# A change to a kernel

A Trainium2 kernel in Tile. Each change is traced through the code before it is run; then its result is given, and at the end why.

## The inputs

From the reference program:

~~~python
kernel_name = 'mk_xattn_ffn_d4_seqx_r4_756ab0'
~~~

The reference program's inputs, by name, type and shape:

~~~text
x: float32 [16, 256, 256]
ctx_2048: float32 [16, 256, 512]
itok_Bx1_68_817: int32 [16, 1]
mask_BxS2_if0: int32 [16, 256]
mask_BxS2_ik0: int32 [16, 256]
mask_BxS2_fk1: float32 [16, 256]
L0_xattn_b: float32 [256]
L0_ffn_router_w: float32 [256, 8]
L0_ffn_w1: float32 [8, 256, 1024]
L0_ffn_w2: float32 [8, 1024, 256]
L0_ffn_bias: float32 [1, 1, 256]
L1_xattn_W_in: float32 [256, 256]
L1_xattn_b_in: float32 [256]
L1_xattn_g_res: float32 [256]
L1_xattn_g_init: float32 [512]
L1_ffn_gate_w: float32 [8, 256]
L1_ffn_w_gate: float32 [8, 256, 352]
L1_ffn_w_up: float32 [8, 256, 352]
L1_ffn_w_down: float32 [8, 352, 256]
L1_ffn_sw_gate: float32 [256, 352]
L1_ffn_sw_up: float32 [256, 352]
L1_ffn_sw_down: float32 [352, 256]
L1_ffn_shared_gate_w: float32 [1, 256]
L2_xattn_b: float32 [1]
L2_ffn_n1_w: float32 [256]
L2_ffn_n2_w: float32 [256]
L2_ffn_wq: float32 [256, 256]
L2_ffn_wk: float32 [256, 256]
L2_ffn_wv: float32 [256, 256]
L2_ffn_wo: float32 [256, 256]
L2_ffn_qn_w: float32 [16]
L2_ffn_kn_w: float32 [16]
L2_ffn_gate_w: float32 [4, 256]
L2_ffn_e0_up: float32 [512, 256]
L2_ffn_e0_down: float32 [256, 512]
L2_ffn_e1_w1: float32 [512, 256]
L2_ffn_e1_w2: float32 [512, 256]
L2_ffn_e1_down: float32 [256, 512]
L2_ffn_e2_l1: float32 [512, 256]
L2_ffn_e2_l2: float32 [512, 512]
L2_ffn_e2_l3: float32 [512, 512]
L2_ffn_e2_l4: float32 [256, 512]
L2_ffn_e3_down: float32 [256, 256]
L2_ffn_e3_up: float32 [512, 256]
L2_ffn_e3_out: float32 [256, 512]
L3_xattn_W_src: float32 [512, 512]
L3_xattn_b_src: float32 [512]
L3_xattn_W_tgt: float32 [256, 256]
L3_xattn_b_tgt: float32 [256]
L3_xattn_W_out: float32 [256, 512]
L3_xattn_b_out: float32 [256]
L3_ffn_weight: float32 [256, 256]
L3_ffn_bias: float32 [256]
~~~

## The kernel

This version passes the check below. Parts that the changes do not touch are left out, as marked.

~~~python
import math
from contextlib import ExitStack
import concourse.bass as bass
import concourse.tile as tile
from concourse import mybir, bass_isa
from concourse.masks import make_identity
from concourse._compat import with_exitstack
F32 = mybir.dt.float32
BF16 = mybir.dt.bfloat16
I32 = mybir.dt.int32
U32 = mybir.dt.uint32
AF = mybir.ActivationFunctionType
ALU = mybir.AluOpType
AX = mybir.AxisListType
PSUM = bass.MemoryType.PSUM
DRAM = bass.MemoryType.DRAM
P = 128
B, S, D = 16, 256, 256
NT = B * 2
# ... lines 20 to 25 stand in the diff
@with_exitstack
def tile_kernel(ctx: ExitStack, tc: tile.TileContext, a, out):
    nc = tc.nc
    V, A, G, T = nc.vector, nc.scalar, nc.gpsimd, nc.tensor
    dma = nc.sync.dma_start
    const = ctx.enter_context(tc.tile_pool(name="const", bufs=1))
    aw = ctx.enter_context(tc.tile_pool(name="aw", bufs=2))
    sm = ctx.enter_context(tc.tile_pool(name="sm", bufs=4))
    ps = {}
    def psums(stack, name, mm, tr, acc):
        for k, n in (("mm", mm), ("tr", tr), ("acc", acc)):
            ps[k] = stack.enter_context(tc.tile_pool(name=f"{name}_{k}", bufs=n, space=PSUM))
    def pmm():
        return ps["mm"].tile([P, 512], F32, name="pmm", tag="pmm")
    def ptr():
        return ps["tr"].tile([P, 512], F32, name="ptr", tag="ptr")
    def pacc():
        return ps["acc"].tile([P, 512], F32, name="pacc", tag="pacc")
    def ct(shape, name, dt=F32):
        return const.tile(shape, dt, name=name, tag=name)
    def small(n, name, dt=F32, bufs=4):
        return sm.tile([P, n], dt, name=name, tag=name, bufs=bufs)
    ident = ct([P, P], "ident")
# ... lines 49 to 51 left out
    ones_bf = ct([P, P], "ones_bf", BF16)
# ... lines 53 to 58 left out
    for c in range(2):
        for j in range(4):
            for k in range(3):
                G.affine_select(
                    selw[:, c, :], selw[:, c, :], [[0, P]], ALU.not_equal, 1.0,
                    base=-(32 * j + 2 * k + c), channel_multiplier=1,
# ... lines 65 to 68 left out
    iota = ct([P, 256], "iota")
    G.iota(iota, [[1, 256]], base=0, channel_multiplier=0, allow_small_or_imprecise_dtypes=True)
    desc = ct([P, 8], "desc")
    G.iota(desc, [[-1, 8]], base=8, channel_multiplier=0, allow_small_or_imprecise_dtypes=True)
    def row_bc(ap, n, name, pool=const):
        t = pool.tile([P, n], F32, name=name, tag=name)
        dma(t, ap.unsqueeze(0).to_broadcast([P, n]))
        return t
    def col(ap, c, name, pool=const):
        t = pool.tile([P, c], F32, name=name, tag=name)
# ... lines 79 to 84 stand in the diff
        turn[0] ^= 1
        if turn[0] if on is None else on is V:
            if scale is None:
                V.tensor_copy(dst, src)
            else:
                V.tensor_scalar(dst, src, scale, None, ALU.mult)
        else:
            if scale is None:
                A.copy(dst, src)
            else:
                A.activation(dst, src, AF.Copy, scale=scale)
    def rsqrt(dst, src, mul, add, n):
        t = small(n, f"rsq{n}")
        G.tensor_scalar(t, src, mul, add, ALU.mult, ALU.add)
        G.tensor_tensor(dst, t, neghalf[:, :n], ALU.pow)
    def ln_stats(b, premul=1.0):
        mv = sm.tile([P, 2, 2], F32, name="mv", tag="mv")
# ... lines 102 to 108 left out
    def normed(dst, b, t, mv, r, split=None):
        src = xs[b][:, t, :]
        if split:
            src = src.rearrange("p (h d) -> p h d", d=split)
        V.tensor_scalar(dst, src, mv[:, t, 0:1], r[:, t : t + 1], ALU.subtract, ALU.mult)
# ... lines 114 to 120 left out
    def transposed(dst, src, scale=None, on=None):
        p = ptr().rearrange("p (c t) -> p c t", c=2)
        for c in range(2):
            for t in range(2):
                T.transpose(p[:, c, t * P : (t + 1) * P], src[:, t, c * P : (c + 1) * P], ident)
        if scale is None:
            evac(dst, p, on=on)
        else:
            for c in range(2):
                evac(dst[:, c, :], p[:, c, :], scale[:, c : c + 1])
# ... lines 131 to 134 left out
            return pool.tile([P, 512], F32, name="big", tag="big", bufs=bufs)
        return tile_
    def score_max(cp, t, QT, KT, n, put, mask=None, causal=False):
# ... lines 138 to 142 left out
        for i in range(2):
            c = 2 * cp + i
            for j in range(4):
                rows = slice(32 * j, 32 * j + n)
# ... lines 147 to 152 left out
    def probs(cp, kc, QT, KT, n, bias, scale, minus=None, mask=None, causal=False):
# ... lines 154 to 158 left out
        for i in range(2):
            c = 2 * cp + i
            if minus is not None:
                for j in range(4):
                    rows = slice(32 * j, 32 * j + 32)
                    T.matmul(sc[j][:, i, :], lhsT=sel[rows, i, :], rhs=minus[rows, :], start=True, stop=False)
            for j in range(4):
                rows = slice(32 * j, 32 * j + n)
# ... lines 167 to 184 left out
    def heads_transposed(dst, src, h0, on=None):
# ... lines 186 to 188 left out
        evac(dst, p, on=on)
# ... lines 190 to 258 left out
    def top2(pr, n, E, ohs, ms):
        cand = sm.tile([P, n, E], F32, name=f"cand{n}", tag=f"cand{n}", bufs=2)
        cm = small(n, f"cm{n}", bufs=2)
        dbc = desc[:, 8 - E :].unsqueeze(1).to_broadcast([P, n, E])
        for k in range(2):
            V.tensor_reduce(ms[k], pr, AX.X, ALU.max)
            V.tensor_tensor(cand, pr, ms[k].unsqueeze(2).to_broadcast([P, n, E]), ALU.is_equal)
            V.tensor_tensor(cand, cand, dbc, ALU.mult)
            V.tensor_reduce(cm, cand, AX.X, ALU.max)
            V.tensor_tensor(ohs[k], cand, cm.unsqueeze(2).to_broadcast([P, n, E]), ALU.is_equal)
            if k == 0:
                V.tensor_scalar(cand, ohs[0], -2.0, None, ALU.mult)
                V.tensor_tensor(pr, pr, cand, ALU.add)
    def at_work(b):
        return 0 <= b < B
    def do(f, b, *more):
        if at_work(b):
            f(b, *more)
# ... lines 277 to 280 left out
    with ExitStack() as l01:
        c01 = l01.enter_context(tc.tile_pool(name="c01", bufs=1))
        dram = l01.enter_context(tc.tile_pool(name="dram", bufs=1, space=DRAM))
        xe = [dram.tile([8 * CAP, D], F32, name=f"xe{k}", tag=f"xe{k}") for k in range(2)]
        ye = [dram.tile([8 * CAP + 1, D], F32, name=f"ye{k}", tag=f"ye{k}") for k in range(2)]
        def t01(shape, name, dt=F32):
            return c01.tile(shape, dt, name=name, tag=name)
        idx4 = [t01([P, 8, 2], f"idx{g}", U32) for g in range(B // 4)]
        wk4 = [t01([P, 2, 8], f"wk{g}") for g in range(B // 4)]
        def idx(b, t, k):
            return idx4[b // 4][:, 2 * (b % 4) + t, k : k + 1]
# ... lines 292 to 298 stand in the diff
            ring[0] = rings(at[0], 10)
            psums(l0, "ps0", 6, 1, 1)
            l0.enter_context(tc.manual_schedule(engines={mybir.EngineType.PE}))
            bk = c0.tile([B, S], F32, name="bk")
            dma(bk, a["L0_b"].unsqueeze(0).to_broadcast([B, S]))
            lens_i = c0.tile([B, 1], I32, name="lens_i")
            dma(lens_i, a["itok"])
            lens = c0.tile([B, 1], F32, name="lens")
            V.tensor_copy(lens, lens_i)
            bias = c0.tile([B, S], F32, name="bias")
            V.tensor_scalar(bias, iota[:B], lens, -1.0e12, ALU.is_ge, ALU.mult)
            V.tensor_tensor(bias, bias, bk, ALU.add)
            biasd = dram.tile([B, S], F32, name="biasd", tag="biasd")
# ... lines 312 to 322 stand in the diff
            V.memset(zero, 0.0)
            for k in range(2):
                for i in range(4):
                    dma(xe[k][i * 1024 : (i + 1) * 1024, :].rearrange("(p r) d -> p (r d)", p=P), zero)
                dma(ye[k][8 * CAP :, :], zero[0:1, :D])
            qpads = []
            for i in range(4):
                q = c0.tile([P, 16, 32], F32, name=f"qpad{i}")
                V.memset(q, 0.0)
                V.memset(q[:, :, 16], 1.0)
                qpads.append(q)
            kpads, vpads = [], []
            for i in range(3):
                k = c0.tile([P, 4, S], F32, name=f"kpad{i}")
                V.memset(k, 1.0)
                kpads.append(k)
# ... lines 339 to 344 stand in the diff
            def prepare(b):
                dma(xs[b], a["x"][b].rearrange("(t p) d -> p t d", p=P))
                val = load_v(b)
                KT = KTs[b] = kpads[b % 3]
                for j in range(4):
                    dma(
                        KT[32 * j : 32 * j + 16, :, :],
                        a["ctxT"][b, :D, :].rearrange("(c j i) k -> j i c k", j=4, i=16)[j],
                    )
                    dma(KT[32 * j + 16 : 32 * j + 17, :, :], biasd[b : b + 1, :].unsqueeze(1).to_broadcast([1, 4, S]))
                va = vas[b] = vpads[b % 3]
                G.tensor_copy(va[:, :, :, :16], val.rearrange("p k (h d) -> p k h d", d=16))
                mv, r = ln_stats(b, 16.0)
# ... lines 358 to 380 left out
            def back(b, t):
                p = ptr()
                for c in range(4):
                    T.transpose(p[:, c * P : (c + 1) * P], oTs[b][:, c, t * P : (t + 1) * P], ident)
                o = at[0].tile([P, D], F32, name="o", tag="o", bufs=3)
                normalized(t, p.rearrange("p (h d) -> p h d", d=32), o.rearrange("p (h d) -> p h d", d=16))
                G.tensor_tensor(xs[b][:, t, :], xs[b][:, t, :], o, ALU.add)
                if t == 1:
                    mv, r = ln_stats(b)
# ... lines 390 to 395 stand in the diff
            def router(b):
                g = b // 4
                if b % 4 == 0:
                    lgs[g] = sm.tile([P, 8, 8], F32, name="lg0", tag="lg0", bufs=2)
                p = ptr()
# ... lines 401 to 407 left out
                if b % 4 == 3:
                    pr = sm.tile([P, 8, 8], F32, name="pr0", tag="pr0", bufs=2)
# ... lines 410 to 412 left out
            def slots(g):
                oh = lgs.pop(g)
# ... lines 415 to 423 left out
                pos = sm.tile([P, 16, 8], F32, name="pos", tag="pos", bufs=2)
# ... lines 425 to 427 left out
                slot = small(16, "slot", bufs=2)
# ... lines 429 to 432 left out
                first = small(16, "first", bufs=2)
# ... lines 434 to 437 left out
                for b in range(4 * g, 4 * g + 4):
                    for t in range(2):
                        for k in range(2):
                            G.indirect_dma_start(
                                out=xe[k], out_offset=bass.IndirectOffsetOnAxis(ap=idx(b, t, k), axis=0),
                                in_=xns[b][:, t, :], in_offset=None,
                                bounds_check=8 * CAP - 1, oob_is_err=False,
                            )
            prepare(0)
            for t in range(2):
# ... lines 448 to 453 stand in the diff
                        do(back, b - 1, 0)
                    if u == 1:
                        do(queries, b + 2, 0, QTs)
                    if u == 2:
# ... lines 458 to 465 left out
                    if u == 2:
                        do(queries, b + 1, 0, QMs)
                    do(values, b, u)
# ... lines 469 to 475 stand in the diff
                dma(w1, a["w1"][e].rearrange("(c p) f -> p c f", p=P))
                w2 = w0p.tile([P, 8, D], F32, name="w2", tag="w2")
                dma(w2, a["w2"][e].rearrange("(c p) d -> p c d", p=P))
                for k in range(2):
# ... lines 480 to 482 left out
                    for c in range(2):
                        p = ptr()
# ... lines 485 to 487 left out
                    hT = []
                    for f in range(8):
# ... lines 490 to 493 left out
                        A.activation(h, p, AF.Gelu_apprx_tanh)
                        hT.append(h)
                    yo = e0.tile([P, 4, D], F32, name="yo", tag="yo")
                    for s in range(4):
                        p = pacc()
                        for f in range(8):
# ... lines 500 to 571 stand in the diff
                        G.indirect_dma_start(
                            out=y, out_offset=None, in_=ye[k],
# ... lines 574 to 676 stand in the diff
        t = pool.tile([P, k, n1 - n0], F32, name=name, tag=tag or name, bufs=bufs)
        dma(t, a[name][:, n0:n1].rearrange("(c p) n -> p c n", p=P))
        return t
    with ExitStack() as l2:
        c2 = l2.enter_context(tc.tile_pool(name="c2", bufs=1))
        def t2(shape, name, dt=F32):
            return c2.tile(shape, dt, name=name, tag=name)
        dram2 = l2.enter_context(tc.tile_pool(name="dram2", bufs=1, space=DRAM))
        xfd = [dram2.tile([P, 2, S], F32, name=f"xfd{b}", tag=f"xfd{b}") for b in range(B)]
        lg = t2([P, NT, 4], "lg2")
        e0u, e0d = weight(c2, "e0_upT", D, 0, 512), weight(c2, "e0_downT", 512, M, D)
        with ExitStack() as l2a:
            ca = l2a.enter_context(tc.tile_pool(name="ca", bufs=1))
            wp = at[0] = l2a.enter_context(tc.tile_pool(name="at2", bufs=2))
# ... lines 691 to 727 left out
            for i in range(3):
                v = ta([P, 2, 16, 32], f"vpad2{i}")
                G.memset(v, 1.0)
                vpads.append(v)
            kmi = ta([NT, P], "kmi", I32)
            dma(kmi, a["kmask"].rearrange("b (t p) -> (b t) p", p=P))
            kmf = ta([NT, P], "kmf")
            V.tensor_scalar(kmf, kmi, -1.0, 1.0, ALU.mult, ALU.add)
            p = ptr()
            T.transpose(p[:, :NT], kmf, ident[:NT, :NT])
            kcol = ta([P, NT], "kcol")
            V.tensor_scalar(kcol, p[:, :NT], -MASKED, b0, ALU.mult, ALU.add)
# ... lines 740 to 747 stand in the diff
                mb = wp.tile([P, S], BF16, name="mb", tag="mb")
                G.tensor_scalar(mb, mi, 1.0, MASKED, ALU.subtract, ALU.mult)
                mv, r = ln_stats(b, 32.0)
                xns[b] = aw.tile([P, 2, D], F32, name="xn", tag="xn", bufs=3)
                for t in range(2):
                    normed(xns[b][:, t, :], b, t, mv, r)
                QT = wp.tile([P, 2, S], F32, name="QTx", tag="QTx")
                uT = wp.tile([P, 2, S], F32, name="uT", tag="uT")
                X[b] = Heads32(b, QT, KT, val, mb, lambda kc: kcol[:, 2 * b + kc : 2 * b + kc + 1], 1.0, b0, uT)
# ... lines 757 to 765 left out
            def prepare(b):
                mv, r = ln_stats(b)
                rr = rms_of_normed(mv, r, 1.1920929e-07)
                hhs[b] = wp.tile([P, 2, D], F32, name="hh", tag="hh")
                s2 = small(2, "s2")
# ... lines 771 to 773 left out
                hTs[b] = wp.tile([P, 2, S], F32, name="hT", tag="hT", bufs=1)
                KTs[b] = wp.tile([P, 4, S], F32, name="KT", tag="KT", bufs=3)
# ... lines 776 to 783 left out
            def project(b, t):
                tok = slice(t * P, (t + 1) * P)
# ... lines 786 to 798 left out
                ss = small(32, "ss32")
# ... lines 800 to 808 left out
            def heads(b, t):
                tok = slice(t * P, (t + 1) * P)
# ... lines 811 to 846 left out
            def out_project(b):
                mv, r = stats.pop(b)
                xn = wp.tile([P, 2, D], F32, name="xc", tag="xc")
# ... lines 850 to 852 left out
                ss = small(2, "ss")
# ... lines 854 to 860 left out
                V.tensor_tensor(xn[:, :, M:], xn[:, :, M:], p[:, :, : D - M], ALU.add)
                for t in range(2):
                    G.tensor_tensor(xs[b][:, t, :], xs[b][:, t, :], xn[:, t, :], ALU.add)
                    A.activation(hh[:, t, :], xn[:, t, :], AF.Square, accum_out=ss[:, t : t + 1])
                r2 = small(2, "r2")
                rsqrt(r2, ss, 1.0 / D, 1.1920929e-07, 2)
# ... lines 867 to 873 stand in the diff
                p, xf = ptr(), xfs.pop(b)
                for t in range(2):
                    for c in range(2):
                        T.matmul(
                            p[:, 4 * t : 4 * t + 4], lhsT=xf[:, c, t * P : (t + 1) * P], rhs=gw2[:, c, :],
                            start=(c == 0), stop=(c == 1),
                        )
                V.tensor_scalar(
                    lg[:, 2 * b : 2 * b + 2, :], p[:, :8].rearrange("p (t e) -> p t e", t=2), FMAX, -FMAX, ALU.min, ALU.max
                )
# ... lines 884 to 930 left out
        wp = l2.enter_context(tc.tile_pool(name="wp2", bufs=2))
# ... lines 932 to 941 left out
        pr = t2([P, NT, 4], "pr2")
        oh = t2([P, 2, NT, 4], "oh2")
        m12 = t2([P, 2, NT], "m122")
# ... lines 945 to 947 left out
        msum = t2([P, NT], "msum2")
# ... lines 949 to 972 left out
        def down(w, hs, e, tb):
            for s in range(4):
# ... lines 975 to 978 left out
                xt = xs[i // 2][:, i % 2, M:]
                V.scalar_tensor_tensor(xt, p[:, : D - M], wts[:, i, e : e + 1], xt, ALU.mult, ALU.add)
        with tc.manual_schedule(engines={mybir.EngineType.PE}):
# ... lines 982 to 989 left out
            ):
                for tb in range(0, 8, 2):
                    xf = [[xfT[:, c, i * 512 : (i + 1) * 512] for c in range(2)] for i in (tb, tb + 1)]
# ... lines 993 to 998 left out
    with ExitStack() as l3:
        c3 = l3.enter_context(tc.tile_pool(name="c3", bufs=1))
        wp = at[0] = l3.enter_context(tc.tile_pool(name="wp3", bufs=2))
        ring[0] = rings(at[0], 10)
        def t3(shape, name, dt=F32):
# ... lines 1004 to 1040 left out
        V.tensor_reduce(wmax, wf, AX.XY, ALU.max, apply_absolute_value=True)
# ... lines 1042 to 1046 left out
        X, tTs, cTs, mrbs, xns = {}, {}, {}, {}, {}
# ... lines 1048 to 1055 left out
            xns[b] = aw.tile([P, 2, D], F32, name="xn", tag="xn", bufs=3)
# ... lines 1057 to 1182 left out
    for name, of, swapped in _INS:
# ... lines 1184 to 1192 left out
~~~

## The check

Each version is built for the chip and then run in the instruction-level simulator with its race detector on. The run must end, and the outputs must be finite and agree with the reference within bounds. A version can fail by a data race, a semaphore race, a deadlock, NaN or inf, wrong values, a read of memory that it has not written, or a refusal by the build. The simulator fills memory that was never written with NaN and refuses most reads of bytes that still belong to an earlier tile. Tile gives a tile its slot at its first write; tiles of one tag take their slots in the order in which the code first writes them, while other ready work may be reordered; a deadlock over slots is found when the kernel is built.

## Change 1, to the kernel above

~~~diff
--- before.py
+++ after.py
@@ -20,6 +20,8 @@
 CAP = B * S // 8
 BIG = 3.0e38
 FMAX = 3.4028234663852886e38
+BLK = 256
+NBLK = (2 * B * S + 8 * (BLK - 1)) // BLK
 MASKED = 2.0 ** 100
 ATTN_SCALE3 = 1.0 / math.sqrt(32.0)
 SSM_EPS = 0.001
@@ -79,6 +81,18 @@
         with nc.allow_non_contiguous_dma(reason="a vector of parameters"):
             dma(t, ap.rearrange("(c p) -> p c", p=P))
         return t
+    keep = ctx.enter_context(tc.tile_pool(name="keep", bufs=1, space=DRAM))
+    xslots = keep.tile([NBLK * BLK, D], F32, name="xslots")
+    yslots = keep.tile([NBLK * BLK, D], F32, name="yslots")
+    idx1 = ct([P, 2, NT], "idx1", U32)
+    wk1 = ct([P, 2, NT], "wk1")
+    steps1 = ct([P, B], "steps1")
+    G.iota(steps1, [[BLK, B]], base=0, channel_multiplier=0, allow_small_or_imprecise_dtypes=True)
+    before = ct([P, P], "before")
+    V.memset(before, 1.0)
+    G.affine_select(before, before, [[1, P]], ALU.is_gt, 0.0, base=0, channel_multiplier=-1)
+    ones = ct([P, P], "ones")
+    V.memset(ones, 1.0)
     xs = [ct([P, 2, D], f"x{b}") for b in range(B)]
     turn = [0]
     def evac(dst, src, scale=None, on=None):
@@ -292,7 +306,7 @@
         def wk(b, t, k):
             return wk4[b // 4][:, k, 2 * (b % 4) + t : 2 * (b % 4) + t + 1]
         w0 = l01.enter_context(ExitStack())
-        w0p = w0.enter_context(tc.tile_pool(name="w0p", bufs=2))
+        w0p = w0.enter_context(tc.tile_pool(name="w0p", bufs=2, side="right"))
         with ExitStack() as l0:
             c0 = l0.enter_context(tc.tile_pool(name="c0", bufs=1))
             at[0] = l0.enter_context(tc.tile_pool(name="at0", bufs=2))
@@ -312,11 +326,6 @@
             dma(biasd, bias)
             rw = c0.tile([P, 2, 8], F32, name="rw")
             dma(rw, a["router_w"].rearrange("(c p) e -> p c e", p=P))
-            before = c0.tile([P, P], F32, name="before")
-            V.memset(before, 1.0)
-            G.affine_select(before, before, [[1, P]], ALU.is_gt, 0.0, base=0, channel_multiplier=-1)
-            ones = c0.tile([P, P], F32, name="ones")
-            V.memset(ones, 1.0)
             eoff = c0.tile([P, 8], F32, name="eoff")
             G.iota(eoff, [[CAP, 8]], base=0, channel_multiplier=0, allow_small_or_imprecise_dtypes=True)
             zero = c0.tile([P, 2048], F32, name="zero")
@@ -339,6 +348,7 @@
                 v = c0.tile([P, 2, 16, 32], F32, name=f"vpad{i}")
                 G.memset(v, 1.0)
                 vpads.append(v)
+            bias0 = row_bc(a["L0_bias"].rearrange("o q d -> (o q d)"), D, "bias0", c0)
             carry = [c0.tile([P, 16], F32, name="carry0")]
             V.memset(carry[0], 0.0)
             KTs, vas, qps, QTs, QMs, oTs, Os, pTs, xns, xnTs, lgs = ({} for _ in range(11))
@@ -390,6 +400,7 @@
                     xns[b] = at[0].tile([P, 2, D], F32, name="xn0", tag="xn0", bufs=8)
                     for tt in range(2):
                         normed(xns[b][:, tt, :], b, tt, mv, r)
+                        G.tensor_tensor(xs[b][:, tt, :], xs[b][:, tt, :], bias0, ALU.add)
             def turned(b):
                 xnTs[b] = aw.tile([P, 2, S], F32, name="xnT", tag="xnT")
                 transposed(xnTs[b], xns[b], on=A)
@@ -448,6 +459,9 @@
                 queries(0, t, QTs)
             for b in range(-1, B + 1):
                 do(prepare, b + 2)
+                if 3 < b < 4 + (NBLK * BLK + 1023) // 1024:
+                    rows = xslots[(b - 4) * 1024 : min((b - 3) * 1024, NBLK * BLK), :]
+                    dma(rows.rearrange("(p r) d -> p (r d)", p=P), zero[:, : rows.shape[0] * 2])
                 for u in range(4):
                     do(exps, b, u)
                     if u == 0:
@@ -469,7 +483,96 @@
                 do(router, b - 1)
                 do(queries, b + 1, 1, QMs)
             slots(3)
-        psums(l01, "ps1", 4, 2, 2)
+        c1 = l01.enter_context(tc.tile_pool(name="c1", bufs=1))
+        wpE = l01.enter_context(ExitStack())
+        wp = wpE.enter_context(tc.tile_pool(name="wpE", bufs=2))
+        def t1(shape, name, dt=F32):
+            return c1.tile(shape, dt, name=name, tag=name)
+        g_init = row_bc(a["g_init"][:D], D, "g_init", c1)
+        b_in = row_bc(a["b_in"], D, "b_in", c1)
+        g_res = col(a["g_res"], 2, "g_res", c1)
+        w_in = t1([P, 2, D], "w_in")
+        dma(w_in, a["W_inT"].rearrange("(c p) e -> p c e", p=P))
+        gw = t1([P, 2, 9], "gw")
+        with nc.allow_non_contiguous_dma(reason="a column of parameters"):
+            dma(gw[:, :, :8], a["L1_gate_wT"].rearrange("(c p) e -> p c e", p=P))
+            dma(gw[:, :, 8:], a["shared_gate_wT"].rearrange("(c p) e -> p c e", p=P))
+        iop = t1([P, 2], "iop")
+        G.iota(iop, [[P, 2]], base=0, channel_multiplier=1, allow_small_or_imprecise_dtypes=True)
+        tri = t1([P, 2, S], "tri")
+        V.memset(tri, 1.0)
+        decay = t1([P, 2, S], "decay")
+        V.memset(decay, 0.0)
+        for c in range(2):
+            G.affine_select(tri[:, c, :], tri[:, c, :], [[1, S]], ALU.is_ge, 0.0, base=-P * c, channel_multiplier=-1)
+            for k in range(14):
+                G.affine_select(
+                    decay[:, c, :], decay[:, c, :], [[1, S]], ALU.not_equal,
+                    math.exp(-SSM_EPS) * (-math.expm1(-SSM_EPS)) ** k, base=-P * c - k, channel_multiplier=-1,
+                )
+        marked = t1([P, 2, B], "marked")
+        plug = t1([P, 2, B], "plug")
+        ends = t1([P, 2, B], "ends")
+        def cumulated(dst, src):
+            for lc in range(2):
+                p = pacc()
+                for c in range(lc + 1):
+                    T.matmul(p[:, :B], lhsT=tri[:, c, lc * P : (lc + 1) * P], rhs=src[:, c, :], start=(c == 0), stop=(c == lc))
+                V.tensor_scalar(dst[:, lc, :], p[:, :B], -1.0, None, ALU.add)
+        def patch_ends():
+            pl_i = t1([B, S], "pl_i", I32)
+            dma(pl_i, a["plens"])
+            pl = t1([B, S], "pl")
+            V.tensor_copy(pl, pl_i)
+            plT = t1([P, 2, B], "plT")
+            for c in range(2):
+                p = ptr()
+                T.transpose(p[:, :B], pl[:, c * P : (c + 1) * P], ident[:B, :B])
+                V.tensor_copy(plT[:, c, :], p[:, :B])
+            cumulated(ends, plT)
+            wrap = t1([P, 2, B], "wrap")
+            V.tensor_scalar(wrap, ends, 0.0, float(S), ALU.is_lt, ALU.mult)
+            V.tensor_tensor(ends, ends, wrap, ALU.add)
+        def mark(b):
+            p = pacc()
+            hit = wp.tile([P, 2, S], BF16, name="hit", tag="hit")
+            for c in range(2):
+                V.tensor_scalar(hit[:, c, :], iota, ends[:, c, b : b + 1], None, ALU.is_equal)
+            for lc in range(2):
+                for c in range(2):
+                    T.matmul(p[:, lc : lc + 1], lhsT=hit[:, c, lc * P : (lc + 1) * P], rhs=ones_bf[:, :1], start=(c == 0), stop=(c == 1))
+            V.tensor_scalar(marked[:, :, b], p[:, 0:2], 1.0, None, ALU.min)
+        def plugs():
+            cumulated(plug, marked)
+            V.tensor_scalar(plug, plug, 0.0, float(S - 1), ALU.max, ALU.min)
+        deps, takes, hs1, hT1, xnT1 = {}, {}, {}, {}, {}
+        def patches(b):
+            cx = wp.tile([P, 2, 512], F32, name="cx", tag="cx")
+            dma(cx, a["ctx"][b].rearrange("(c p) d -> p c d", p=P))
+            ss = small(2, "ss")
+            u = wp.tile([P, 2, D], F32, name="u", tag="u")
+            for c in range(2):
+                junk = wp.tile([P, 512], F32, name="junk", tag="junk", bufs=1)
+                A.activation(junk, cx[:, c, :], AF.Square, accum_out=ss[:, c : c + 1])
+            rp = small(2, "rp")
+            rsqrt(rp, ss, 1.0 / 512.0, 1e-5, 2)
+            for c in range(2):
+                V.scalar_tensor_tensor(u[:, c, :], cx[:, c, :D], rp[:, c : c + 1], g_init, ALU.mult, ALU.mult)
+            dep = deps[b] = wp.tile([P, 2, D], F32, name="dep", tag="dep", bufs=4)
+            p = pmm().rearrange("p (c d) -> p c d", c=2)
+            for lc in range(2):
+                for c in range(lc + 1):
+                    T.matmul(p[:, lc, :], lhsT=decay[:, c, lc * P : (lc + 1) * P], rhs=u[:, c, :], start=(c == 0), stop=(c == lc))
+            V.tensor_tensor(dep, p, b_in.unsqueeze(1).to_broadcast([P, 2, D]), ALU.add)
+            p = ptr()
+            for lc in range(2):
+                T.transpose(p[:, lc * P : (lc + 1) * P], plug[:, lc, b : b + 1].to_broadcast([P, P]), ident)
+            take = takes[b] = wp.tile([P, 2, S], F32, name="take", tag="take", bufs=4)
+            for c in range(2):
+                V.tensor_scalar(take[:, c, :], p[:, :S], iop[:, c : c + 1], None, ALU.is_equal)
+        psE = l01.enter_context(ExitStack())
+        psums(psE, "ps1", 4, 2, 2)
+        patch_ends()
         with tc.tile_pool(name="e0", bufs=2) as e0:
             for e in range(8):
                 w1 = w0p.tile([P, 2, 1024], F32, name="w1", tag="w1")
@@ -500,72 +603,21 @@
                             T.matmul(p[:, :D], lhsT=hT[f][:, s * P : (s + 1) * P], rhs=w2[:, f, :], start=(f == 0), stop=(f == 7))
                         V.tensor_copy(yo[:, s, :], p[:, :D])
                     dma(ye[k][e * CAP : (e + 1) * CAP, :].rearrange("(s p) d -> p s d", p=P), yo)
+                for b in range(4 * e, min(4 * e + 4, B)):
+                    mark(b)
+                if e == 4:
+                    plugs()
+                if e > 5:
+                    patches(e - 6)
+        psE.close()
         w0.close()
         with ExitStack() as l1:
-            c1 = l1.enter_context(tc.tile_pool(name="c1", bufs=1))
-            w1p = l1.enter_context(tc.tile_pool(name="w1p", bufs=2))
-            wp = l1.enter_context(tc.tile_pool(name="wp", bufs=2))
-            def t1(shape, name, dt=F32):
-                return c1.tile(shape, dt, name=name, tag=name)
-            bias0 = row_bc(a["L0_bias"].rearrange("o q d -> (o q d)"), D, "bias0", c1)
-            b_in = row_bc(a["b_in"], D, "b_in", c1)
-            g_init = row_bc(a["g_init"][:D], D, "g_init", c1)
-            g_res = col(a["g_res"], 2, "g_res", c1)
-            w_in = t1([P, 2, D], "w_in")
-            dma(w_in, a["W_inT"].rearrange("(c p) e -> p c e", p=P))
-            gw = t1([P, 2, 9], "gw")
-            with nc.allow_non_contiguous_dma(reason="a column of parameters"):
-                dma(gw[:, :, :8], a["L1_gate_wT"].rearrange("(c p) e -> p c e", p=P))
-                dma(gw[:, :, 8:], a["shared_gate_wT"].rearrange("(c p) e -> p c e", p=P))
-            iop = t1([P, 2], "iop")
-            G.iota(iop, [[P, 2]], base=0, channel_multiplier=1, allow_small_or_imprecise_dtypes=True)
-            tri = t1([P, 2, S], "tri")
-            V.memset(tri, 1.0)
-            decay = t1([P, 2, S], "decay")
-            V.memset(decay, 0.0)
-            for c in range(2):
-                G.affine_select(tri[:, c, :], tri[:, c, :], [[1, S]], ALU.is_ge, 0.0, base=-P * c, channel_multiplier=-1)
-                for k in range(14):
-                    G.affine_select(
-                        decay[:, c, :], decay[:, c, :], [[1, S]], ALU.not_equal,
-                        math.exp(-SSM_EPS) * (-math.expm1(-SSM_EPS)) ** k, base=-P * c - k, channel_multiplier=-1,
-                    )
-            pl_i = t1([B, S], "pl_i", I32)
-            dma(pl_i, a["plens"])
-            pl = t1([B, S], "pl")
-            V.tensor_copy(pl, pl_i)
-            plT = t1([P, 2, B], "plT")
-            for c in range(2):
-                p = ptr()
-                T.transpose(p[:, :B], pl[:, c * P : (c + 1) * P], ident[:B, :B])
-                V.tensor_copy(plT[:, c, :], p[:, :B])
-            def cumulated(dst, src):
-                for lc in range(2):
-                    p = pacc()
-                    for c in range(lc + 1):
-                        T.matmul(p[:, :B], lhsT=tri[:, c, lc * P : (lc + 1) * P], rhs=src[:, c, :], start=(c == 0), stop=(c == lc))
-                    V.tensor_scalar(dst[:, lc, :], p[:, :B], -1.0, None, ALU.add)
-            ends = t1([P, 2, B], "ends")
-            cumulated(ends, plT)
-            wrap = t1([P, 2, B], "wrap")
-            V.tensor_scalar(wrap, ends, 0.0, float(S), ALU.is_lt, ALU.mult)
-            V.tensor_tensor(ends, ends, wrap, ALU.add)
-            marked = t1([P, 2, B], "marked")
-            for b in range(B):
-                p = pacc()
-                hit = wp.tile([P, 2, S], BF16, name="hit", tag="hit")
-                for c in range(2):
-                    V.tensor_scalar(hit[:, c, :], iota, ends[:, c, b : b + 1], None, ALU.is_equal)
-                for lc in range(2):
-                    for c in range(2):
-                        T.matmul(p[:, lc : lc + 1], lhsT=hit[:, c, lc * P : (lc + 1) * P], rhs=ones_bf[:, :1], start=(c == 0), stop=(c == 1))
-                V.tensor_scalar(marked[:, :, b], p[:, 0:2], 1.0, None, ALU.min)
-            plug = t1([P, 2, B], "plug")
-            cumulated(plug, marked)
-            V.tensor_scalar(plug, plug, 0.0, float(S - 1), ALU.max, ALU.min)
-            xT = t1([P, 2, B * S], "xT")
+            xnS = l1.enter_context(ExitStack())
+            xnp = xnS.enter_context(tc.tile_pool(name="xnp", bufs=1, side="right"))
+            xn1 = [xnp.tile([P, 2, D], F32, name=f"xn1{b}", tag=f"xn1{b}") for b in range(B)]
+            xTd = [dram.tile([P, 2, S], F32, name=f"xTd{b}", tag=f"xTd{b}") for b in range(B)]
             lg = t1([P, NT, 9], "lg")
-            for b in range(B):
+            def gather(b):
                 for t in range(2):
                     for k in range(2):
                         y = wp.tile([P, D], F32, name=f"y{k}", tag=f"y{k}", bufs=2)
@@ -574,103 +626,234 @@
                             in_offset=bass.IndirectOffsetOnAxis(ap=idx(b, t, k), axis=0),
                         )
                         V.scalar_tensor_tensor(xs[b][:, t, :], y, wk(b, t, k), xs[b][:, t, :], ALU.mult, ALU.add)
-                    G.tensor_tensor(xs[b][:, t, :], xs[b][:, t, :], bias0, ALU.add)
-                cx = wp.tile([P, 2, 512], F32, name="cx", tag="cx")
-                dma(cx, a["ctx"][b].rearrange("(c p) d -> p c d", p=P))
-                ss = small(2, "ss")
-                u = wp.tile([P, 2, D], F32, name="u", tag="u")
-                for c in range(2):
-                    junk = wp.tile([P, 512], F32, name="junk", tag="junk", bufs=1)
-                    A.activation(junk, cx[:, c, :], AF.Square, accum_out=ss[:, c : c + 1])
-                rp = small(2, "rp")
-                rsqrt(rp, ss, 1.0 / 512.0, 1e-5, 2)
-                for c in range(2):
-                    V.scalar_tensor_tensor(u[:, c, :], cx[:, c, :D], rp[:, c : c + 1], g_init, ALU.mult, ALU.mult)
-                dep = wp.tile([P, 2, D], F32, name="dep", tag="dep")
-                p = pmm().rearrange("p (c d) -> p c d", c=2)
-                for lc in range(2):
-                    for c in range(lc + 1):
-                        T.matmul(p[:, lc, :], lhsT=decay[:, c, lc * P : (lc + 1) * P], rhs=u[:, c, :], start=(c == 0), stop=(c == lc))
-                evac(dep, p)
-                p = ptr()
-                for lc in range(2):
-                    T.transpose(p[:, lc * P : (lc + 1) * P], plug[:, lc, b : b + 1].to_broadcast([P, P]), ident)
-                take = wp.tile([P, 2, S], F32, name="take", tag="take")
-                for c in range(2):
-                    V.tensor_scalar(take[:, c, :], p[:, :S], iop[:, c : c + 1], None, ALU.is_equal)
                 mv, r = ln_stats(b)
                 rr = rms_of_normed(mv, r, 1e-5)
                 s2 = small(2, "s2")
                 G.tensor_tensor(s2, r, rr, ALU.mult)
-                xn = aw.tile([P, 2, D], F32, name="xn", tag="xn", bufs=3)
-                for t in range(2):
-                    normed(xn[:, t, :], b, t, mv, s2)
-                hT = aw.tile([P, 2, S], F32, name="xnT", tag="xnT")
-                transposed(hT, xn, g_res)
+                hs1[b] = aw.tile([P, 2, D], F32, name="xn", tag="xn", bufs=3)
+                for t in range(2):
+                    normed(hs1[b][:, t, :], b, t, mv, s2)
+            def turned1(b):
+                hT1[b] = aw.tile([P, 2, S], F32, name="xnT", tag="xnT")
+                p = ptr().rearrange("p (c t) -> p c t", c=2)
+                for c in range(2):
+                    for t in range(2):
+                        T.transpose(p[:, c, t * P : (t + 1) * P], hs1[b][:, t, c * P : (c + 1) * P], ident)
+                for c in range(2):
+                    evac(hT1[b][:, c, :], p[:, c, :], g_res[:, c : c + 1], on=A)
+                del hs1[b]
+            def depool(b):
+                dep, take, hT = deps.pop(b), takes.pop(b), hT1.pop(b)
+                p = pmm().rearrange("p (t d) -> p t d", t=2)
                 for t in range(2):
                     tok = slice(t * P, (t + 1) * P)
-                    p = pacc()
                     for c in range(2):
-                        T.matmul(p[:, :D], lhsT=hT[:, c, tok], rhs=w_in[:, c, :], start=(c == 0), stop=False)
+                        T.matmul(p[:, t, :], lhsT=hT[:, c, tok], rhs=w_in[:, c, :], start=(c == 0), stop=False)
                     for c in range(2):
-                        T.matmul(p[:, :D], lhsT=take[:, c, tok], rhs=dep[:, c, :], start=False, stop=(c == 1))
-                    V.tensor_tensor(xs[b][:, t, :], xs[b][:, t, :], p[:, :D], ALU.add)
-                    G.tensor_tensor(xs[b][:, t, :], xs[b][:, t, :], b_in, ALU.add)
+                        T.matmul(p[:, t, :], lhsT=take[:, c, tok], rhs=dep[:, c, :], start=False, stop=(c == 1))
+                V.tensor_tensor(xs[b], xs[b], p, ALU.add)
                 mv, r = ln_stats(b)
-                xn = aw.tile([P, 2, D], F32, name="xn", tag="xn", bufs=3)
-                for t in range(2):
-                    normed(xn[:, t, :], b, t, mv, r)
-                transposed(xT[:, :, b * S : (b + 1) * S], xn)
-                p = pacc()
-                for t in range(2):
-                    tok = slice(b * S + t * P, b * S + (t + 1) * P)
+                for t in range(2):
+                    normed(xn1[b][:, t, :], b, t, mv, r)
+            def experts_in(b):
+                xnT1[b] = wp.tile([P, 2, S], F32, name="xnT1", tag="xnT1", bufs=3)
+                transposed(xnT1[b], xn1[b], on=A)
+                dma(xTd[b], xnT1[b])
+            def gates(b):
+                p, xT = pacc(), xnT1.pop(b)
+                for t in range(2):
                     for c in range(2):
-                        T.matmul(p[:, 16 * t : 16 * t + 9], lhsT=xT[:, c, tok], rhs=gw[:, c, :], start=(c == 0), stop=(c == 1))
+                        T.matmul(
+                            p[:, 16 * t : 16 * t + 9], lhsT=xT[:, c, t * P : (t + 1) * P], rhs=gw[:, c, :],
+                            start=(c == 0), stop=(c == 1),
+                        )
                 V.tensor_copy(lg[:, 2 * b : 2 * b + 2, :], p[:, :32].rearrange("p (t e) -> p t e", t=2)[:, :, :9])
-            comb = t1([P, NT, 9], "comb")
+            psA = l1.enter_context(ExitStack())
+            psums(psA, "psa", 3, 3, 2)
+            with tc.manual_schedule(engines={mybir.EngineType.PE}):
+                for s in range(-1, B + 2):
+                    do(gather, s + 1)
+                    do(experts_in, s - 1)
+                    do(turned1, s)
+                    if s > -1:
+                        do(patches, s + 2)
+                    do(gates, s - 1)
+                    do(depool, s)
+            psA.close()
+            wpE.close()
+            rt = l1.enter_context(tc.tile_pool(name="rt", bufs=1))
+            wp = l1.enter_context(tc.tile_pool(name="wp", bufs=2))
+            def t1(shape, name, dt=F32):
+                return rt.tile(shape, dt, name=name, tag=name)
+            sw = [t1([P, 2, 352], n) for n in ("swg", "swu")]
+            for t, n in zip(sw, ("sw_gate", "sw_up")):
+                dma(t, a[n].rearrange("(c p) i -> p c i", p=P))
+            swd = t1([P, 3, D], "swd")
+            dma(swd[:, :2, :], a["sw_down"][:256, :].rearrange("(c p) d -> p c d", p=P))
+            dma(swd[:96, 2, :], a["sw_down"][256:, :])
+            comb = t1([P, NT, 8], "comb")
+            sgate = t1([P, NT], "sgate")
             pr = t1([P, NT, 8], "pr1")
             oh = t1([P, 2, NT, 8], "oh1")
-            m12 = t1([P, 2, NT], "m12")
             softmax(pr, lg[:, :, :8], NT, 8)
-            A.activation(comb[:, :, 8], lg[:, :, 8], AF.Sigmoid)
-            top2(pr, NT, 8, [oh[:, k] for k in range(2)], [m12[:, k] for k in range(2)])
+            A.activation(sgate, lg[:, :, 8], AF.Sigmoid)
+            top2(pr, NT, 8, [oh[:, k] for k in range(2)], [wk1[:, k] for k in range(2)])
             msum = t1([P, NT], "msum")
-            V.tensor_tensor(msum, m12[:, 0], m12[:, 1], ALU.add)
+            V.tensor_tensor(msum, wk1[:, 0], wk1[:, 1], ALU.add)
             V.reciprocal(msum, msum)
             for k in range(2):
-                V.tensor_tensor(m12[:, k], m12[:, k], msum, ALU.mult)
-                V.tensor_tensor(oh[:, k], oh[:, k], m12[:, k].unsqueeze(2).to_broadcast([P, NT, 8]), ALU.mult)
-            V.tensor_tensor(comb[:, :, :8], oh[:, 0], oh[:, 1], ALU.add)
-            for e in range(9):
-                wg = w1p.tile([P, 2, 352], F32, name="wg", tag="wg")
-                wu = w1p.tile([P, 2, 352], F32, name="wu", tag="wu")
-                wd = w1p.tile([P, 3, D], F32, name="wd", tag="wd")
-                sg, su, sd = (a[n] if e == 8 else a[m][e] for n, m in (("sw_gate", "w_gate"), ("sw_up", "w_up"), ("sw_down", "w_down")))
-                dma(wg, sg.rearrange("(c p) i -> p c i", p=P))
-                dma(wu, su.rearrange("(c p) i -> p c i", p=P))
-                dma(wd[:, :2, :], sd[:256, :].rearrange("(c p) d -> p c d", p=P))
-                dma(wd[:96, 2, :], sd[256:, :])
-                for tb in range(8):
-                    tok = slice(tb * 512, (tb + 1) * 512)
-                    hT = []
-                    for i in range(3):
-                        n = min(P, 352 - i * P)
-                        pg, pu = pmm(), pmm()
-                        for p, w in ((pg, wg), (pu, wu)):
-                            for c in range(2):
-                                T.matmul(p[:n], lhsT=w[:, c, i * P : i * P + n], rhs=xT[:, c, tok], start=(c == 0), stop=(c == 1))
-                        sl = wp.tile([P, 512], F32, name="sl", tag="sl", bufs=3)
-                        A.activation(sl[:n], pg[:n], AF.Silu)
-                        h = wp.tile([P, 512], F32, name="h1", tag="h1", bufs=6)
-                        V.tensor_tensor(h[:n], sl[:n], pu[:n], ALU.mult)
-                        hT.append((h, n))
-                    for s in range(4):
-                        i = 4 * tb + s
-                        p = pacc()
-                        for k, (h, n) in enumerate(hT):
-                            T.matmul(p[:, :D], lhsT=h[:n, s * P : (s + 1) * P], rhs=wd[:n, k, :], start=(k == 0), stop=(k == 2))
-                        xt = xs[i // 2][:, i % 2, :]
-                        V.scalar_tensor_tensor(xt, p[:, :D], comb[:, i, e : e + 1], xt, ALU.mult, ALU.add)
+                V.tensor_tensor(wk1[:, k], wk1[:, k], msum, ALU.mult)
+            psums(l1, "psb", 5, 1, 2)
+            l1.enter_context(tc.manual_schedule(engines={mybir.EngineType.PE}))
+            flat = "p t e -> p (t e)"
+            pos = t1([P, 2, NT, 8], "pos1")
+            tot = [t1([P, NT, 8], f"tot{i}") for i in range(2)]
+            p = [pmm() for _ in range(4)]
+            for k in range(2):
+                T.matmul(p[k][:, :D], lhsT=before, rhs=oh[:, k].rearrange(flat), start=True, stop=True)
+                T.matmul(p[2 + k][:, :D], lhsT=ones, rhs=oh[:, k].rearrange(flat), start=True, stop=True)
+            V.tensor_copy(pos[:, 0].rearrange(flat), p[0][:, :D])
+            V.tensor_copy(tot[1].rearrange(flat), p[2][:, :D])
+            V.tensor_tensor(pos[:, 1].rearrange(flat), tot[1].rearrange(flat), p[1][:, :D], ALU.add)
+            V.tensor_tensor(tot[0].rearrange(flat), tot[1].rearrange(flat), p[3][:, :D], ALU.add)
+            own = t1([P, NT, 8], "own")
+            V.tensor_copy(own, tot[0])
+            step, i = 1, 0
+            while step < NT:
+                V.tensor_copy(tot[1 - i][:, :step, :], tot[i][:, :step, :])
+                V.tensor_tensor(tot[1 - i][:, step:, :], tot[i][:, step:, :], tot[i][:, : NT - step, :], ALU.add)
+                step, i = 2 * step, 1 - i
+            total = tot[i][:, NT - 1, :]
+            earlier = tot[1 - i]
+            V.tensor_tensor(earlier, tot[i], own, ALU.subtract)
+            big = t1([P, 8, B], "big1")
+            V.tensor_tensor(
+                big, total.unsqueeze(2).to_broadcast([P, 8, B]),
+                steps1.unsqueeze(1).to_broadcast([P, 8, B]), ALU.is_gt,
+            )
+            upto = [t1([P, 8], f"upto{i}") for i in range(2)]
+            V.tensor_reduce(upto[0], big, AX.X, ALU.add)
+            nblk = t1([P, 8], "nblk")
+            V.tensor_copy(nblk, upto[0])
+            i = 0
+            for step in (1, 2, 4):
+                V.tensor_copy(upto[1 - i][:, :step], upto[i][:, :step])
+                V.tensor_tensor(upto[1 - i][:, step:], upto[i][:, step:], upto[i][:, : 8 - step], ALU.add)
+                i = 1 - i
+            first = t1([P, 8], "first1")
+            V.tensor_tensor(first, upto[i], nblk, ALU.subtract)
+            V.tensor_scalar(first, first, float(BLK), None, ALU.mult)
+            V.tensor_tensor(earlier, earlier, first.unsqueeze(1).to_broadcast([P, NT, 8]), ALU.add)
+            slot = t1([P, 2, NT], "slot1")
+            for k in range(2):
+                V.tensor_tensor(pos[:, k], pos[:, k], earlier, ALU.add)
+                V.tensor_tensor(pos[:, k], pos[:, k], oh[:, k], ALU.mult)
+                V.tensor_reduce(slot[:, k], pos[:, k], AX.X, ALU.add)
+            V.tensor_copy(idx1, slot)
+            past = t1([1, NBLK, 8], "past")
+            V.tensor_tensor(
+                past, upto[i][:1].unsqueeze(1).to_broadcast([1, NBLK, 8]),
+                iota[:1, :NBLK].unsqueeze(2).to_broadcast([1, NBLK, 8]), ALU.is_le,
+            )
+            whof = t1([1, NBLK], "whof")
+            V.tensor_reduce(whof, past, AX.X, ALU.add)
+            V.tensor_scalar(whof, whof, 7.0, None, ALU.min)
+            who = t1([1, NBLK], "who", I32)
+            V.tensor_copy(who, whof)
+            for b in range(B):
+                for t in range(2):
+                    for k in range(2):
+                        G.indirect_dma_start(
+                            out=xslots, out_offset=bass.IndirectOffsetOnAxis(ap=idx1[:, k, 2 * b + t : 2 * b + t + 1], axis=0),
+                            in_=xn1[b][:, t, :], in_offset=None,
+                        )
+            xnS.close()
+            w1p = l1.enter_context(tc.tile_pool(name="w1p", bufs=2, side="right"))
+            def gate_up(wg, wu, src, h, n0, n):
+                pg, pu = pmm(), pmm()
+                for p, w in ((pg, wg), (pu, wu)):
+                    for c in range(2):
+                        T.matmul(p[:n], lhsT=w[:, c, n0 : n0 + n], rhs=src[:, c, :], start=(c == 0), stop=(c == 1))
+                sl = wp.tile([P, 512], F32, name="sl", tag="sl")
+                A.activation(sl[:n], pg[:n], AF.Silu)
+                V.tensor_tensor(h[:n], sl[:n], pu[:n], ALU.mult)
+            def shared_down(tb, hT):
+                for s in range(4):
+                    i = 4 * tb + s
+                    p = pacc()
+                    for k, (h, n) in enumerate(hT):
+                        T.matmul(p[:, :D], lhsT=h[:n, s * P : (s + 1) * P], rhs=swd[:n, k, :], start=(k == 0), stop=(k == 2))
+                    xt = xs[i // 2][:, i % 2, :]
+                    V.scalar_tensor_tensor(xt, p[:, :D], sgate[:, i : i + 1], xt, ALU.mult, ALU.add)
+            last = None
+            for tb in range(8):
+                hT = []
+                xT = wp.tile([P, 2, 512], F32, name="xT", tag="xT", bufs=3)
+                for i in range(2):
+                    dma(xT[:, :, i * S : (i + 1) * S], xTd[2 * tb + i])
+                for i in range(3):
+                    n = min(P, 352 - i * P)
+                    h = wp.tile([P, 512], F32, name="h1", tag="h1", bufs=6)
+                    gate_up(sw[0], sw[1], xT, h, i * P, n)
+                    hT.append((h, n))
+                if last:
+                    shared_down(*last)
+                last = (tb, hT)
+            shared_down(*last)
+            W, xi1, h1s = {}, {}, {}
+            def fetch(n):
+                e = nc.sync.value_load(who[0:1, n : n + 1], min_val=0, max_val=7)
+                W[n] = [w1p.tile([P, 2, 352], F32, name=m, tag=m, bufs=3) for m in ("wg", "wu")]
+                W[n].append(w1p.tile([P, 3, D], F32, name="wd", tag="wd", bufs=3))
+                for t, m in zip(W[n], ("w_gate", "w_up")):
+                    dma(t, a[m][bass.ds(e, 1)].rearrange("o (c p) i -> p (o c) i", p=P))
+                src = a["w_down"][bass.ds(e, 1)]
+                dma(W[n][2][:, :2, :], src[:, :256, :].rearrange("o (c p) d -> p (o c) d", p=P))
+                dma(W[n][2][:96, 2, :], src[:, 256:, :].rearrange("o p d -> p (o d)"))
+                xi1[n] = w1p.tile([P, 2, D], F32, name="xi1", tag="xi1", bufs=3)
+                dma(xi1[n], xslots[n * BLK : (n + 1) * BLK, :].rearrange("(s p) d -> p s d", p=P))
+            def block_in(n):
+                x = w1p.tile([P, 2, BLK], F32, name="xi1T", tag="xi1T")
+                transposed(x, xi1.pop(n), on=A)
+                xi1[n] = x
+            def block_up(n):
+                x, (wg, wu, _) = xi1.pop(n), W[n]
+                pg, pu, p2 = (pmm().rearrange("p (i t) -> p i t", i=2) for _ in range(3))
+                for p, w in ((pg, wg), (pu, wu)):
+                    for i in range(2):
+                        for c in range(2):
+                            T.matmul(p[:, i, :], lhsT=w[:, c, i * P : (i + 1) * P], rhs=x[:, c, :], start=(c == 0), stop=(c == 1))
+                for i, w in enumerate((wg, wu)):
+                    for c in range(2):
+                        T.matmul(p2[:96, i, :], lhsT=w[:, c, 256:352], rhs=x[:, c, :], start=(c == 0), stop=(c == 1))
+                h = h1s[n] = w1p.tile([P, 3, BLK], F32, name="hb", tag="hb")
+                sl = w1p.tile([P, 3, BLK], F32, name="slb", tag="slb", bufs=1)
+                A.activation(sl[:, :2, :], pg, AF.Silu)
+                A.activation(sl[:96, 2, :], p2[:96, 0, :], AF.Silu)
+                V.tensor_tensor(h[:, :2, :], sl[:, :2, :], pu, ALU.mult)
+                V.tensor_tensor(h[:96, 2, :], sl[:96, 2, :], p2[:96, 1, :], ALU.mult)
+            def block_down(n):
+                h, wd = h1s.pop(n), W.pop(n)[2]
+                p = pacc().rearrange("p (t d) -> p t d", t=2)
+                for t in range(2):
+                    for k in range(3):
+                        m = P if k < 2 else 96
+                        T.matmul(p[:, t, :], lhsT=h[:m, k, t * P : (t + 1) * P], rhs=wd[:m, k, :], start=(k == 0), stop=(k == 2))
+                y = w1p.tile([P, 2, D], F32, name="yb", tag="yb")
+                V.tensor_copy(y, p)
+                dma(yslots[n * BLK : (n + 1) * BLK, :].rearrange("(s p) d -> p s d", p=P), y)
+            for n in range(2):
+                fetch(n)
+            block_in(0)
+            for n in range(NBLK + 1):
+                if n + 2 < NBLK:
+                    fetch(n + 2)
+                if n + 1 < NBLK:
+                    block_in(n + 1)
+                if n < NBLK:
+                    block_up(n)
+                if n:
+                    block_down(n - 1)
     M = 64
     def weight(pool, name, k, n0, n1, tag=None, bufs=None):
         k = k // P
@@ -740,8 +923,17 @@
             X, hhs, hTs, xns, KTs, QTs, QMs, oTs, aos, aoTs, Os, pTs, stats, xfs = ({} for _ in range(14))
             norms = ta([P, 6 * B], "norms")
             def x_prepare(b):
+                for t in range(2):
+                    for k in range(2):
+                        y = wp.tile([P, D], F32, name=f"y{k}", tag=f"y{k}", bufs=2 - k)
+                        i = 2 * b + t
+                        G.indirect_dma_start(
+                            out=y, out_offset=None, in_=yslots,
+                            in_offset=bass.IndirectOffsetOnAxis(ap=idx1[:, k, i : i + 1], axis=0),
+                        )
+                        V.scalar_tensor_tensor(xs[b][:, t, :], y, wk1[:, k, i : i + 1], xs[b][:, t, :], ALU.mult, ALU.add)
                 val = load_v(b)
-                KT = wp.tile([P, 2, S], F32, name="KTx", tag="KTx", bufs=3)
+                KT = wp.tile([P, 2, S], F32, name="KTx", tag="KTx")
                 dma(KT, a["ctxT"][b, :D, :].rearrange("(c p) k -> p c k", p=P))
                 mi = wp.tile([P, S], I32, name="mi", tag="mi")
                 dma(mi, a["kmask"][b].unsqueeze(0).to_broadcast([P, S]))
@@ -867,7 +1059,7 @@
                 for t in range(2):
                     G.tensor_scalar(hh[:, t, :], xn[:, t, :], r2[:, t : t + 1], None, ALU.mult)
             def experts_in(b):
-                xfs[b] = wp.tile([P, 2, S], F32, name="xf", tag="xf")
+                xfs[b] = wp.tile([P, 2, S], F32, name="xf", tag="xf", bufs=1)
                 transposed(xfs[b], hhs.pop((b, 1)), n2w)
                 dma(xfd[b], xfs[b])
             def gates(b):
~~~

### Trace

1. The hunks, in order:
 - constants BLK and NBLK;
 - const/DRAM tiles `xslots`, `yslots`, `idx1`, `wk1`, `steps1`, `before`, `ones`;
 - `w0p` moves to the right side;
 - `before` and `ones` leave `c0`, and `bias0` enters it;
 - `bias0` is added inside `back`;
 - `xslots` is zeroed in trips 4 and up;
 - layer-1 setup moves before the layer-0 experts, with `mark`, `plugs` and `patches` run between experts;
 - `gather`, `turned1`, `depool`, `experts_in` and `gates` run as a pipeline on pools psA, xnp and wpE;
 - routing by 256-row blocks: scatter to `xslots`, the shared expert, 39 blocks to `yslots`;
 - `x_prepare` gathers from `yslots`; KTx goes 3 to 2;
 - xf goes 2 to 1.

2. Block count. NBLK = (8192 + 2040)//256 = 39, so there are 9984 rows. With 8192 assignments over 8 experts, the sum of ceil(count/256) is at most 39. An expert gets at most 4096 rows, and `steps1` runs 0 to 3840, so the `is_gt` count reaches 16. The capacity holds.

3. Is every row of `xslots` written? The condition is 3 < b < 4 + 10, so b = 4..13. Trip 4 writes rows 0..1023: r = 8, 2048 columns of `zero`. Trip 13 writes 9216..9983: 768 rows, r = 6, 1536 columns. Shapes agree, and the last trip B = 16 lies beyond. Padding rows read as zeros, not NaN.

4. Does adding `bias0` early change the router? `normed` reads `xs[b][:, tt, :]` on the line before the add, and `ln_stats` ran before both. The dispatch sends `xns`, so only the residual carries the bias, as it did after the old gather. `bias0` is loaded by `row_bc` before the loop.

5. `b_in` moves into `dep`. The matmul of `take` with `dep` selects one row per token if `take` is one-hot. `plug` is clamped to 0..255 and `iop` covers 0..255 over two c, so exactly one match exists and `b_in` comes in once. The `dep` add has one PSUM input, which VectorE may take.

6. Marks: e = 0..3 mark batches 0..15, `plugs()` at e = 4, `patches(0)` at e = 6 and `patches(1)` at e = 7. All columns of `marked` exist before `plugs`, and `ends` comes from `patch_ends()`, called after `psums(psE, ...)`. Closed.

7. Pipeline. s = -1: `gather(0)`. s = 0: `gather(1)`, `turned1(0)`, `patches(2)`, `depool(0)`. s = 1: `gather(2)`, `experts_in(0)`, `turned1(1)`, `patches(3)`, `gates(0)`, `depool(1)`. s = 16: `experts_in(15)`, `gates(15)`. Each read follows its write. `dep` and `take` have three live of 4 slots, `xn` two of 3, and `xnT` is consumed in the same trip. The fixed PE order never wants a slot whose release lies later.

8. PSUM: 6+1+1, 4+2+2, 3+3+2 and 5+1+2 all make 8 banks, and psE and psA close before the next set opens. In `depool` both t halves share a bank. The second `start=True` clears bits but not data, as the Trainium skill's PSUM page says; the t = 0 group is complete by then, so its numbers stay. `block_up` and `block_down` likewise finish each group before the next opens.

9. Pool nesting. Left: c01, c1, wpE, e0; e0 leaves, then wpE is closed while on top, then rt and wp open. Right: w0p, then xnp, then w1p, each closed before the next. The order is a stack on both sides. `wp` is rebound only after the last call of `gather` and `patches`.

10. Routing. `pos[:, 1]` includes the tile's k = 0 total from `p[2]`, and `tot[0]` holds both totals. Steps 1, 2, 4, 8, 16 toggle i five times, ending at i = 1; `own` is a separate copy, so `tot[0]` can take the exclusive sum. The 8-wide scan has three steps, ends at i = 1, and `first` = (upto - nblk)*256. Slots are distinct and below 9984, so the scatter without bounds check stays inside. Four `pmm` tiles fit in five slots.

11. Block owner: `past` counts experts with `upto` <= n, capped at 7. A tail block runs expert 7 on zeros and writes finite rows nobody gathers. `who` is int32 on partition 0, written before `value_load`, so weight index e is 0..7.

12. Rearranges. For `w_gate`, the expert stride 256*352 equals 2*(128*352), so "(o c)" merges exactly. For `w_down`, the expert stride 352*256 = 90112 against 2*32768 = 65536 does not merge by stride, but o has size 1. Whether the size-1 dimension is dropped is the builder's matter and no printed line decides it.

13. Could `fetch` deadlock? wd has 3 slots. At n = 1, `fetch(3)` wants the slot of wd[0], last read by `block_down(0)` later in that trip. PE order is `block_in(2)`, `block_up(1)`, `block_down(0)`; these need xi1[2], W[1] and h1s[0], all fetched or computed earlier. PE first needs `fetch(3)` in `block_in(3)` at n = 2. The store of y is not needed to release wd[0]. At n = 37 no fetch is made; n = 39 only runs `block_down(38)`. hb has 2 slots: h[2] at n = 2 takes h[0]'s slot after `block_down(0)`. No cycle.

14. Shared expert: h1 has 6 slots and two trips live. tb = 2 takes the slots freed by `shared_down(0, ...)` in trip 1. xT is read back from `xTd`, written by `experts_in`. `sgate` replaces column 8 of the old `comb`; the new `comb` is never touched. `swd[96:, 2]` is never read, since n = 96 there.

15. xn1 memory passes to w1p after `xnS.close()`; the scatters are tracked readers, so the first w1p writes wait. w1p takes 16896 + 9216 + 6144 + 4096 + 6144 + 3072 + 4096 = 49664 bytes, rt about 20 KiB and wp 28 KiB, beside 32 KiB of xs and about 12 KiB of c1: clear of 208 KiB as far as printed.

16. Layer 2 space: y0 and y1 add 3072 bytes, KTx and xf give back 4096, const adds 256+256+64+512+512 = 1600, net +576. The full total cannot be formed. The order of `experts_in` and `gates` around the single xf slot is left out, so that risk is unclosed but not shown.

17. `x_prepare` gathers y and adds to `xs[b]` before `ln_stats(b, 32.0)`; `idx1` and `wk1` live in const, and `yslots` has all 39 blocks written. The two k gathers use separate tags.

18. Weighing: no printed line gives a certain fault. The riskiest new access is the wd slot reuse at `fetch(n + 2)` before `block_down(n - 1)`, closed because PE needs nothing of that fetch before `block_down`. What remains is the size-1 merge, layer-2 space and the xf slot. The forecast is a pass.

Verdict before the run: it passes the check (chance of passing: 80 in 100).

### Result

The version passed the check.

## Why change 1 passed

A near version produced NaN or inf:

~~~text
NonfiniteError: xslots_159 has 19712 nan elements, 30.078125%
~~~

From that version to this one:

~~~diff
--- before.py
+++ after.py
@@ -460,4 +460,7 @@
             for b in range(-1, B + 1):
                 do(prepare, b + 2)
+                if 3 < b < 4 + (NBLK * BLK + 1023) // 1024:
+                    rows = xslots[(b - 4) * 1024 : min((b - 3) * 1024, NBLK * BLK), :]
+                    dma(rows.rearrange("(p r) d -> p (r d)", p=P), zero[:, : rows.shape[0] * 2])
                 for u in range(4):
                     do(exps, b, u)
~~~

The easiest place to break is the padding inside a block. `first` starts each expert at a multiple of `BLK`, so an expert's last block can hold rows that no scatter through `idx1` writes. Yet `fetch` loads all of `xslots[n * BLK : (n + 1) * BLK, :]`.

The near version lacked only the zeroing lines. Its message counts 19712 NaN elements, 30.078125 %, so the checked piece has 65536 elements. That is 256 rows of 256, the size of one block, and 19712 / 256 = 77 rows. Likely the message names the block load into `xi1`, with 179 rows scattered and 77 never written. That the simulator fills such memory with NaN comes from the statement of the check, not from a skill page.

Here trips b = 4 to 13 store `zero` over rows 0..9983: nine stores of 1024 rows and one of 768. That is all of `NBLK * BLK` = 9984. In the code they precede every scatter into `xslots`, and Tile orders the overlapping DRAM writes, so real rows land on top of the zeros. Padding rows give finite rows in `yslots`, and `idx1` never points at them. What the chip would do with unwritten padding was not run.

The trace in hindsight. The forecast was right. Step 3 decided it: trips 4 to 13, 768 rows in the last, "Padding rows read as zeros, not NaN". Step 18 ranks the `wd` slot as the riskiest access, while the near run shows the padding as the place that really failed; step 3 had closed it. 

The pass settles three open doubts for build and simulator: the size-1 merge in step 12, the layer-2 space in step 16, whose total could not be formed, and the single `xf` slot in step 16, which rested on left-out lines.

To carry over. When rows are scattered into slots rounded up to whole blocks and whole blocks are then loaded, check that an earlier write covers every row up to the rounded total, last partial store included, and comes before the scatter.
